# A change to a kernel

A Trainium2 kernel in raw Bass. Each change is traced through the code before it is run; then its result is given, and at the end why.

## The inputs

From the reference program:

~~~python
kernel_name = 'mk_seq_preln_d1_jaxref_r4_0c29ff'
_drawn_inputs = setup_inputs
def setup_inputs(seed: int=0):
    np.random.seed(seed)
    _w = jnp.asarray
    def _L0_attn_setup():
        import jax, jax.numpy as jnp
        import numpy as np
        B, S, D = (2, 512, 512)
        H, HD = (16, 128)
        RD = 64
        ND = HD - RD
        KVR, QR = (128, 256)
        BASE = 10000.0
        NEG = -1e+30
        def _apply_rope(t):
            half = RD // 2
            seq = t.shape[2]
            inv_freq = 1.0 / BASE ** (jnp.arange(half, dtype=jnp.float32) / half)
            ang = jnp.arange(seq, dtype=jnp.float32)[:, None] * inv_freq
            cos, sin = (jnp.cos(ang), jnp.sin(ang))
            t1, t2 = (t[..., :half], t[..., half:])
            return jnp.concatenate([t1 * cos - t2 * sin, t1 * sin + t2 * cos], axis=-1)
        key = jax.random.key(seed)
        ks = jax.random.split(key, 9)
        def w(k, shape):
            return jax.random.normal(k, shape, jnp.float32) * shape[0] ** (-0.5)
        return {'x': jax.random.normal(ks[0], (B, S, D), jnp.float32), 'Wq_down': w(ks[1], (D, QR)), 'Wq_up': w(ks[2], (QR, H * ND)), 'Wq_rope': w(ks[3], (QR, H * RD)), 'Wkv_down': w(ks[4], (D, KVR)), 'Wk_up': w(ks[5], (KVR, H * ND)), 'Wk_rope': w(ks[6], (D, H * RD)), 'Wv_up': w(ks[7], (KVR, H * HD)), 'Wo': w(ks[8], (H * HD, D))}
    _L0_attn_in = _L0_attn_setup()
    def _L0_ffn_setup():
        import jax, jax.numpy as jnp
        import numpy as np
        D_MODEL = 512
        D_EXPERT = 2048
        EPS = 1e-08
        def ternary_quant(w):
            scale = jnp.mean(jnp.abs(w)) + EPS
            q = jnp.clip(jnp.round(w / scale), -1.0, 1.0) * scale
            return w + jax.lax.stop_gradient(q - w)
        key = jax.random.key(seed)
        k_x, k_up, k_gate, k_down = jax.random.split(key, 4)
        std_in = 1.0 / np.sqrt(D_MODEL)
        std_exp = 1.0 / np.sqrt(D_EXPERT)
        return {'x': jax.random.normal(k_x, (4, 512, D_MODEL), dtype=jnp.float32), 'W_up': jax.random.normal(k_up, (D_EXPERT, D_MODEL), dtype=jnp.float32) * std_in, 'W_gate': jax.random.normal(k_gate, (D_EXPERT, D_MODEL), dtype=jnp.float32) * std_in, 'W_down': jax.random.normal(k_down, (D_MODEL, D_EXPERT), dtype=jnp.float32) * std_exp}
    _L0_ffn_in = _L0_ffn_setup()
    _d = {'L0_attn_x': _L0_attn_in['x'], 'L0_attn_Wq_down': _L0_attn_in['Wq_down'], 'L0_attn_Wq_up': _L0_attn_in['Wq_up'], 'L0_attn_Wq_rope': _L0_attn_in['Wq_rope'], 'L0_attn_Wkv_down': _L0_attn_in['Wkv_down'], 'L0_attn_Wk_up': _L0_attn_in['Wk_up'], 'L0_attn_Wk_rope': _L0_attn_in['Wk_rope'], 'L0_attn_Wv_up': _L0_attn_in['Wv_up'], 'L0_attn_Wo': _L0_attn_in['Wo'], 'L0_ffn_W_up': _L0_ffn_in['W_up'], 'L0_ffn_W_gate': _L0_ffn_in['W_gate'], 'L0_ffn_W_down': _L0_ffn_in['W_down']}
    _x0 = _d['L0_attn_x']
    _d['L0_attn_x'] = jax.random.normal(jax.random.fold_in(jax.random.key(seed), 1), (1, 2048, 512), dtype=_x0.dtype)
    del _x0
    return _d
def setup_inputs(seed=0):
    import zlib
    import numpy as np
    out = dict(_drawn_inputs(seed))
    spreads = {}
    factors = {}
    for name, (base, spread) in spreads.items():
        noise = np.random.default_rng([zlib.crc32(name.encode()), seed]).standard_normal(out[name].shape)
        drawn = base * np.exp(spread * noise) if base else spread * noise
        out[name] = jnp.asarray(drawn.astype(out[name].dtype))
    for name, factor in factors.items():
        out[name] = (out[name] * factor).astype(out[name].dtype)
    return out
~~~

## The kernel

This version passes the check below. Parts that the changes do not touch are left out, as marked.

~~~python
from contextlib import ExitStack
import numpy as np
import concourse.bass as bass
from concourse import mybir
ALU = mybir.AluOpType
ACT = mybir.ActivationFunctionType
AX_X = mybir.AxisListType.X
F32 = mybir.dt.float32
F32R = mybir.dt.float32r
BF16 = mybir.dt.bfloat16
P = 128
LN_EPS = 1e-5
# ... lines 13 to 15 left out
T, D = 2048, 512
H, HD, RD = 16, 128, 64
# ... lines 18 to 24 left out
CH = 512
NC = T // CH
TC = CH // P
PAIRS = H // 2
# ... lines 29 to 34 left out
def load_pair_weights(sp, hbm, pair_w, pair, loaded):
    cols = bass.ds(pair * P, P)
    for name, s0, k in (("Wq_rope", ROT_Q, KQ), ("Wk_rope", ROT_K, KD), ("Wq_up", PLAIN_Q, KQ), ("Wk_up", PLAIN_K, 1)):
        sp.dma_start(pair_w["raw"][:, s0:s0 + k, :],
                     hbm[name].rearrange("(k p) n -> p k n", p=P)[:, :, cols]).then_inc(loaded, 16)
def pair_views(pair_w, j):
    raw, (hi, lo) = pair_w["raw"], pair_w["split"][j]
# ... lines 42 to 47 left out
def latents(nc, hbm, keep, pair_w, xT, qlatT, kvT):
# ... lines 49 to 53 left out
    with ExitStack() as ctx:
        def sb(name, shape, dt=F32):
            return ctx.enter_context(nc.sbuf_tensor(name, shape, dt))
        def sem(name):
            return ctx.enter_context(nc.semaphore(name))
        x = sb("x", [P, NT, D])
        w_raw = sb("wlat_raw", [P, KD, QR + KVR])
        w = [sb(f"wlat_{n}", [P, KD, QR + KVR], F32R) for n in ("hi", "lo")]
# ... lines 62 to 67 left out
        x_loaded = [sem(f"x_loaded{i}") for i in range(NC)]
# ... lines 69 to 89 left out
        def lat(dst, m, c):
            cols = slice(c * CH, (c + 1) * CH)
# ... lines 92 to 96 left out
        def _(sp):
            for c in range(NC):
                rows = slice(TC * c, TC * (c + 1))
                sp.dma_start(x[:, rows, :], hbm["x"].rearrange("(t p) d -> p t d", p=P)[:, rows, :]
                             ).then_inc(x_loaded[c], 16)
                if c == 0:
                    sp.dma_start(w_raw[:, :, 0:QR],
                                 hbm["Wq_down"].rearrange("(k p) n -> p k n", p=P)).then_inc(wlat_loaded, 16)
                    sp.dma_start(w_raw[:, :, QR:QR + KVR],
                                 hbm["Wkv_down"].rearrange("(k p) n -> p k n", p=P)).then_inc(wlat_loaded, 16)
                    sp.dma_start(ident[:], hbm["ident"]).then_inc(ident_loaded, 16)
            load_pair_weights(sp, hbm, pair_w, 0, pair_loaded)
        @block.vector
        def _(dve):
# ... lines 111 to 114 left out
            def chunk_stats(c):
# ... lines 116 to 119 left out
                rows = slice(TC * c, TC * (c + 1))
                nc.vector.tensor_scalar(std[:, rows], mv[:, rows, 1], LN_EPS, None, ALU.add).then_inc(var_ready, 1)
                dve.wait_ge(std_ready, c + 1)
                nc.vector.reciprocal(rstd[:, rows], std[:, rows]).then_inc(rstd_ready if c else rstd_done, 1)
            for c in range(AHEAD):
# ... lines 125 to 127 left out
                if c == 0:
                    dve.wait_ge(rstd_done, 1)
                    for t in range(TC):
                        nc.vector.tensor_scalar(x[:, t, :], x[:, t, :], mv[:, t, 0:1], rstd[:, t:t + 1],
                                                ALU.subtract, ALU.mult).then_inc(xn_ready, 1)
            for c in range(NC + 2):
                for i in range(TC):
                    if c < NC:
                        t = TC * c + i
                        dve.wait_ge(xt_hi_ready, t + 1)
                        nc.vector.tensor_tensor(xT[1][:, :, t * P:(t + 1) * P],
                                                ps[:, t % 2, :].rearrange("p (k n) -> p k n", k=KD),
                                                xT[0][:, :, t * P:(t + 1) * P].bitcast(F32),
                                                ALU.subtract).then_inc(xt_lo_ready, 1)
                    if 1 <= c <= NC and i < NL:
                        dve.wait_ge(lat_hi_ready, NL * (c - 1) + i + 1)
                        nc.vector.scalar_tensor_tensor(lat(1, i, c - 1), ps[:, LAT0 + i, :], lat_scale(i),
                                                       lat(0, i, c - 1).bitcast(F32), ALU.mult,
                                                       ALU.subtract).then_inc(lat_lo_ready, 1)
# ... lines 147 to 156 left out
        def _(pool):
            pool.wait_ge(wlat_hi_ready, 1)
            nc.gpsimd.tensor_tensor(w[1][:], w_raw[:], w[0][:].bitcast(F32), ALU.subtract).then_inc(wlat_lo_ready, 1)
            for c in range(1, NC):
                pool.wait_ge(rstd_ready, c)
                for t in range(TC * c, TC * (c + 1)):
                    nc.gpsimd.tensor_scalar(x[:, t, :], x[:, t, :], mv[:, t, 0:1], rstd[:, t:t + 1],
                                            ALU.subtract, ALU.mult).then_inc(xn_ready, 1)
# ... lines 165 to 168 left out
        def _(act):
            def root(c):
                rows = slice(TC * c, TC * (c + 1))
                act.wait_ge(var_ready, c + 1)
                nc.scalar.activation(std[:, rows], std[:, rows], ACT.Sqrt).then_inc(std_ready, 1)
            for c in range(AHEAD):
                root(c)
                if c == 0:
                    act.wait_ge(wlat_loaded, 32)
                    nc.scalar.copy(w[0][:], w_raw[:]).then_inc(wlat_hi_ready, 1)
# ... lines 179 to 201 left out
        def _(pe):
# ... lines 203 to 239 left out
def heads_inputs(nc, hbm, keep, pair_w, xT, qlatT, kvT):
# ... lines 241 to 245 left out
    with ExitStack() as ctx:
        def sb(name, shape, dt=F32):
            return ctx.enter_context(nc.sbuf_tensor(name, shape, dt))
        def sem(name):
            return ctx.enter_context(nc.semaphore(name))
# ... lines 251 to 253 left out
        wvT = [sb(f"wvT_{n}", [P, 2, P], F32R) for n in ("hi", "lo")]
        wo_raw = sb("wo_raw", [P, 2, D])
        wo = [sb(f"wo_{n}", [P, 2, D], F32R) for n in ("hi", "lo")]
        wvo_out = sb("wvo_out", [P, 2, D])
        by_cos = sb("by_cos", [P, 2, CH])
        by_sin = sb("by_sin", [P, 2, CH])
        rot_out = sb("rot_out", [P, 2, CH])
        plain_out = sb("plain_out", [P, 2, CH])
        ps = ctx.enter_context(nc.psum_tensor("ps_proj", [P, 8, CH], F32))
        tables_loaded = sem("tables_loaded")
        w_loaded = sem("w_loaded")
        w_hi_ready = sem("w_hi_ready")
        w_lo_ready = sem("w_lo_ready")
        wo_hi_ready = sem("wo_hi_ready")
        wv_landed = sem("wv_landed")
        wv_turned = sem("wv_turned")
        wv_hi_ready = sem("wv_hi_ready")
# ... lines 271 to 277 stand in the diff
        multiplied = sem("multiplied")
# ... lines 279 to 290 stand in the diff
            heads = bass.ds(pair * 2, 2)
            load_pair_weights(sp, hbm, pair_w, pair, w_loaded)
            sp.dma_start(wv_raw[:], hbm["Wv_up"].rearrange("p (h n) -> p h n", n=P)[:, heads, :]
                         ).then_inc(w_loaded, 16)
            sp.dma_start(wo_raw[:], hbm["Wo"].rearrange("(h p) n -> p h n", p=P)[:, heads, :]
                         ).then_inc(w_loaded, 16)
        def split_hi(j):
            for raw, hi, _lo in pair_views(pair_w, j):
                last = nc.scalar.copy(hi, raw)
            last.then_inc(w_hi_ready, 1)
        def split_lo(j):
            for raw, hi, lo in pair_views(pair_w, j):
                last = nc.gpsimd.tensor_tensor(lo, raw, hi.bitcast(F32), ALU.subtract)
            last.then_inc(w_lo_ready, 1)
        block = ctx.enter_context(nc.Block())
        @block.sync
        def _(sp):
            sp.dma_start(cos[:], hbm["cos"]).then_inc(tables_loaded, 16)
            sp.dma_start(sin[:], hbm["sin"]).then_inc(tables_loaded, 16)
            with sp.Fori(0, PAIRS // 2) as i:
                for j in range(2):
                    pair = 2 * i + j
                    following = sp.snap((pair + 1) % PAIRS)
                    for c in range(NC):
                        toks = slice(c * CH, (c + 1) * CH)
                        for g in range(2):
                            sp.wait_ge(rot_done, PER_PAIR * j + 2 * c + g + 1)
                            sp.dma_start(hbm["rotT"][ROT[g][0], bass.ds(pair, 1), :, toks],
                                         rot_out[:, g, :]).then_inc(rot_stored[g], 16)
                        for g in range(2):
                            sp.wait_ge(plain_done, PER_PAIR * j + 2 * c + g + 1)
                            sp.dma_start(hbm["plainT"][PLAIN[g][0], bass.ds(pair, 1), :, toks],
                                         plain_out[:, g, :]).then_inc(plain_stored[g], 16)
# ... lines 324 to 326 left out
                    sp.dma_start(hbm["wvo"].rearrange("(h p) n -> p h n", p=P)[:, bass.ds(2 * following, 2), :],
                                 wvo_out[:]).then_inc(wvo_stored, 16)
# ... lines 329 to 332 left out
        def _(act):
            for s in (*plain_stored, wvo_stored):
                act.sem_inc(s, 16)
            with act.Fori(0, PAIRS // 2) as i:
                for j in range(2):
                    for c in range(NC):
                        if c == NC - 1:
                            act.wait_ge(wv_turned, j + 1)
                            nc.scalar.copy(wvT[0][:], ps[:, WV_BANK, 0:2 * P].rearrange("p (h n) -> p h n", h=2)
                                           ).then_inc(wv_hi_ready, 1)
                        for g in range(2):
                            act.wait_ge(plain_ready, PER_PAIR * j + 2 * c + g + 1)
                            act.wait_ge(plain_stored[g], 16)
                            act.sem_inc(plain_stored[g], -16)
                            nc.scalar.copy(plain_out[:, g, :], ps[:, PLAIN0 + g, :]).then_inc(plain_taken, 1)
# ... lines 348 to 350 left out
                        if c == 1:
                            act.wait_ge(w_loaded, 16 * NW * (j + 1))
                            act.sem_inc(wv_landed, 1)
                            split_hi(1 - j)
                            nc.scalar.copy(wo[0][:], wo_raw[:]).then_inc(wo_hi_ready, 1)
                    act.wait_ge(wvo_ready, j + 1)
                    act.wait_ge(wvo_stored, 16)
                    act.sem_inc(wvo_stored, -16)
                    nc.scalar.copy(wvo_out[:], ps[:, WVO0:WVO0 + 2, :]).then_inc(wvo_copied, 1)
                act.sem_inc(plain_ready, -2 * PER_PAIR)
                act.sem_inc(plain_taken, -2 * PER_PAIR)
# ... lines 362 to 369 stand in the diff
                pool.sem_inc(s, 16)
            with pool.Fori(0, PAIRS // 2) as i:
                for j in range(2):
                    for c in range(NC):
                        for g in range(2):
                            pool.wait_ge(multiplied, PER_PAIR * j + 2 * c + g + 1)
                            pool.wait_ge(rot_stored[g], 16)
                            pool.sem_inc(rot_stored[g], -16)
# ... lines 378 to 381 left out
                            pool.sem_inc(rot_done, 1)
                        if c == 1:
                            pool.wait_ge(w_hi_ready, j + 1)
                            split_lo(1 - j)
# ... lines 386 to 393 stand in the diff
            dve.sem_inc(products_free, 2)
            half = P // 2
            with dve.Fori(0, PAIRS // 2) as i:
                for j in range(2):
                    for c in range(NC):
                        toks = slice(c * CH, (c + 1) * CH)
                        if c == NC - 1:
                            dve.wait_ge(wv_hi_ready, j + 1)
                            nc.vector.tensor_tensor(wvT[1][:],
                                                    ps[:, WV_BANK, 0:2 * P].rearrange("p (h n) -> p h n", h=2),
                                                    wvT[0][:].bitcast(F32), ALU.subtract).then_inc(wv_lo_ready, 1)
# ... lines 405 to 424 left out
        def _(pe):
# ... lines 426 to 468 left out
QCH = 256
TPU = QCH // P
UPH = T // QCH
UNITS = 2 * UPH
PIECE = CH
RING = 4
SPLITS = 2 * NC + 1
def pieces(c):
    keys = (c + 1) * QCH
    return [(k, min(PIECE, keys - k)) for k in range(0, keys, PIECE)]
def attention_plan():
    steps = [(u, s) for u in range(UNITS) for s in range(u % UPH + 1)]
    first = [steps.index((u, 0)) for u in range(UNITS)]
    in_turn = {}
    for u in range(UNITS):
        n = u % UPH + 1
# ... lines 485 to 488 left out
    def soften(softmax, count):
        nonlocal softened
        for _ in range(min(count, len(softmax))):
            plan.append(softmax.pop(0))
            softened += 1
    for g in range(TPU * UNITS + 5):
        todo = in_turn.get(g, [])
        score, softmax, out = [], [], []
        if g < TPU * UNITS:
            u, t = divmod(g, TPU)
            score = [("scores", u, t, p) for p in range(len(pieces(u % UPH)))]
        if 0 < g <= TPU * UNITS:
            u, t = divmod(g - 1, TPU)
            softmax = [("exp", u, t, p) for p in range(len(pieces(u % UPH)))]
        if g >= 5:
            out = [("out", *divmod(g - 5, TPU))]
        at = []
        for p in range(len(score)):
            leaves = max(scored + p - RING + 1 - softened, 0)
            at.append(min(max(at[-1] + 1 if at else 0, leaves + 1 if leaves else 0), len(todo)))
        def score_next(k):
            nonlocal scored
            while score and at[0] <= k:
                soften(softmax, scored - RING + 1 - softened)
                plan.append(score.pop(0))
                at.pop(0)
                scored += 1
        if todo and todo[0] in first:
            score_next(0)
            plan.append(("turn", todo[0], *steps[todo[0]]))
            at = [max(x - 1, 0) for x in at]
        for k, n in enumerate(todo + [None]):
# ... lines 521 to 526 left out
            if n is not None:
                plan.append(("values", n, *steps[n]))
            if out:
                plan.append(out.pop(0))
            if n is not None and (n + 1 == len(steps) or n + 1 in first):
                plan.append(("sums", steps[n][0]))
        soften(softmax, len(softmax))
        j, c = divmod(g // TPU, UPH)
        k = TPU * (c - 2) + g % TPU
        if j < 2 and 0 <= k < SPLITS:
            plan.append(("split", j, k))
    return plan
def attention(nc, hbm, keep):
    y, kv, ident = keep["y"], keep["kv"], keep["ident"]
    plan = attention_plan()
    tile_pieces = [(u, t, p) for u in range(UNITS) for t in range(TPU) for p in range(len(pieces(u % UPH)))]
    NPIECES = len(tile_pieces)
    NSTEPS = sum(e[0] == "values" for e in plan)
    piece_no = {x: n for n, x in enumerate(tile_pieces)}
    with ExitStack() as ctx:
        def sb(name, shape, dt=F32):
            return ctx.enter_context(nc.sbuf_tensor(name, shape, dt))
        def sem(name):
            return ctx.enter_context(nc.semaphore(name))
        k_raw, q_raw, w_raw = sb("k_raw", [P, T]), sb("q_raw", [P, T]), sb("wvo_raw", [P, D])
        k = [[sb(f"k_{n}{j}", [P, T], F32R) for n in ("hi", "lo")] for j in range(2)]
        q = [[sb(f"q_{n}{j}", [P, T], F32R) for n in ("hi", "lo")] for j in range(2)]
        w = [[sb(f"wvo_{n}{j}", [P, D], F32R) for n in ("hi", "lo")] for j in range(2)]
        probs = sb("probs", [P, 2, TPU, T])
        turned = [sb(f"turned_{n}", [P, 2, 2, QCH], F32R) for n in ("hi", "lo")]
        o = [sb(f"o_{n}", [P, 2, QCH], F32R) for n in ("hi", "lo")]
        negmax = sb("negmax", [P, 2, RING])
        bias = sb("bias", [P, 2, TPU])
        sums = sb("sums", [P, 4, TPU, RING])
        total = sb("total", [P, 2, TPU])
        share = sb("share", [P, 2, TPU])
        mask_raw = sb("mask_raw", [P, TPU, QCH])
        mask = sb("mask", [P, TPU, QCH], BF16)
        identb = sb("identb", [P, P], BF16)
# ... lines 566 to 577 stand in the diff
        scores_ready = sem("scores_ready")
        max_done = sem("max_done")
        bias_ready = sem("bias_ready")
        exp_done = sem("exp_done")
# ... lines 582 to 593 left out
        def load_qk(sp, pair, head, n, toks, done):
            pr, raw = bass.ds(pair, 1), (q_raw, k_raw)[n]
            sp.dma_start(raw[0:ND, toks], hbm["plainT"][n, pr, ND * head:ND * (head + 1), toks]).then_inc(done, 16)
            for f in range(2):
                r = P // 2 * f + HALF * head
                sp.dma_start(raw[ND + HALF * f:ND + HALF * (f + 1), toks],
                             hbm["rotT"][n, pr, r:r + HALF, toks]).then_inc(done, 16)
        def load_wvo(sp, pair, head, done):
            sp.dma_start(w_raw[:], hbm["wvo"].rearrange("(q h p) n -> q h p n", h=2, p=P)[bass.ds(pair, 1), head, :, :]
                         ).then_inc(done, 16)
        def load_head(sp, pair, head):
            load_qk(sp, pair, head, 1, slice(0, T), k_loaded)
            load_qk(sp, pair, head, 0, slice(0, T), q_loaded)
            load_wvo(sp, pair, head, w_loaded)
        def split_views(j, n):
            if n == 2 * NC:
                return w_raw[:], w[j][0][:], w[j][1][:]
            raw, (hi, lo) = (q_raw, q[j]) if n % 2 else (k_raw, k[j])
            cols = slice(n // 2 * CH, (n // 2 + 1) * CH)
            return raw[:, cols], hi[:, cols], lo[:, cols]
        def split_hi(act, j, n, heads_before):
            if n in (0, 1, 2 * NC):
                loaded, loads = {0: (k_loaded, 3), 1: (q_loaded, 3), 2 * NC: (w_loaded, 1)}[n]
                act.wait_ge(loaded, 16 * loads * (heads_before + 1))
            raw, hi, _ = split_views(j, n)
            nc.scalar.copy(hi, raw).then_inc(split_hi_ready, 1)
        def split_lo(pool, j, n, before):
            pool.wait_ge(split_hi_ready, before + n + 1)
            raw, hi, lo = split_views(j, n)
            nc.gpsimd.tensor_tensor(lo, raw, hi.bitcast(F32), ALU.subtract).then_inc(split_ready, 1)
        block = ctx.enter_context(nc.Block())
        @block.sync
        def _(sp):
            for n in (1, 0):
                load_qk(sp, 0, 0, n, slice(0, CH), first_loaded[0])
# ... lines 629 to 639 stand in the diff
                    load_head(sp, i if j == 0 else sp.snap((i + 1) % PAIRS), 1 - j)
# ... lines 641 to 653 stand in the diff
                for j in range(2):
                    for n in range(SPLITS):
                        split_lo(pool, 1 - j, n, SPLITS * j)
                    pool.drain().then_inc(raw_free, 1)
# ... lines 658 to 663 stand in the diff
            with act.Fori(0, PAIRS) as i:
                for kind, *args in plan:
                    if kind == "split":
                        j, n = args
                        split_hi(act, 1 - j, n, j)
                    if kind == "exp":
                        u, t, p = args
                        n = piece_no[u, t, p]
                        first_key, keys = pieces(u % UPH)[p]
                        act.wait_ge(bias_ready, TPU * u + t + 1)
# ... lines 674 to 677 left out
                    if kind == "turn":
                        n, u, s = args
                        act.wait_ge(turn_ready, n + 1)
                        nc.scalar.copy(turned[0][:, n % 2], ps_turn[:, n % 2]).then_inc(turned_hi_ready, 1)
                    if kind == "sums":
                        u, = args
                        act.wait_ge(o_ready, u + 1)
                        nc.scalar.copy(o[0][:, u % 2, :], ps_o[:, u % 2, 0:QCH]).then_inc(o_hi_ready, 1)
                act.sem_inc(k_loaded, -96)
                act.sem_inc(q_loaded, -96)
                act.sem_inc(w_loaded, -32)
                act.sem_inc(bias_ready, -TPU * UNITS)
                act.sem_inc(turn_ready, -NSTEPS)
# ... lines 691 to 697 stand in the diff
                    if kind == "scores":
                        u, t, p = args
                        tile = pieces(u % UPH)
                        n = piece_no[u, t, p]
# ... lines 702 to 711 left out
                    if kind == "turn":
# ... lines 713 to 715 left out
                        nc.vector.tensor_tensor(turned[1][:, n % 2], ps_turn[:, n % 2],
                                                turned[0][:, n % 2].bitcast(F32),
                                                ALU.subtract).then_inc(turned_lo_ready, 1)
                    if kind == "sums":
                        u, = args
                        dve.wait_ge(o_hi_ready, u + 1)
                        nc.vector.tensor_tensor(o[1][:, u % 2, :], ps_o[:, u % 2, 0:QCH],
                                                o[0][:, u % 2, :].bitcast(F32), ALU.subtract).then_inc(o_lo_ready, 1)
                    if kind == "out":
                        u, t = args
                        dve.wait_ge(out_ready, TPU * u + t + 1)
                        if t == 0:
                            nc.vector.tensor_reduce(total[:, u % 2, :], sums[:, u % 4, :, 0:len(pieces(u % UPH))],
                                                    AX_X, ALU.add).then_inc(share_done, 1)
                            dve.wait_ge(share_done, 2 * u + 1)
# ... lines 731 to 736 stand in the diff
                dve.sem_inc(max_done, -maxima)
                dve.sem_inc(turned_hi_ready, -NSTEPS)
                dve.sem_inc(o_hi_ready, -UNITS)
                dve.sem_inc(out_ready, -TPU * UNITS)
                dve.sem_inc(share_done, -2 * UNITS)
        @block.tensor
# ... lines 743 to 748 stand in the diff
                for kind, *args in plan:
                    if kind == "scores":
                        u, t, p = args
                        j, c = divmod(u, UPH)
                        n = piece_no[u, t, p]
                        first_key, keys = pieces(c)[p]
                        row = TPU * c + t
                        if c % 2 == 0 and (t, p) == (0, 0):
                            pe.wait_ge(split_ready, SPLITS * j + c + 2)
                        pe.wait_ge(exp_done, n + 1)
                        diagonal = first_key + keys == (c + 1) * QCH
                        for m, (x, z) in enumerate(parts(0, 1)):
                            last = nc.tensor.matmul(ps_scores[:, n % RING, 0:keys], q[j][x][:, row * P:(row + 1) * P],
                                                    k[j][z][:, first_key:first_key + keys],
                                                    start=(m == 0), stop=(m == 2 and not diagonal))
                        if diagonal:
# ... lines 765 to 767 left out
                    if kind == "turn":
                        n, u, s = args
                        if s == 0:
                            pe.wait_ge(exp_done, RING + piece_no[u, TPU - 1, len(pieces(u % UPH)) - 1] + 1)
                        pe.wait_ge(turned_lo_ready, n + 1)
                        for kb in range(2):
                            for t in range(TPU):
# ... lines 775 to 778 left out
                    if kind == "values":
                        n, u, s = args
                        if s == 0:
                            pe.wait_ge(out_added, 1 + max(TPU * (u - 1), 0))
                        products = [(x, z, kb) for x, z in ((0, 0), (1, 0), (0, 1)) for kb in range(2)]
                        for m, (x, z, kb) in enumerate(products):
# ... lines 785 to 788 left out
                            last = nc.tensor.matmul(ps_o[:, u % 2, 0:QCH], kv[x][:, 2 * s + kb, :],
                                                    turned[z][:, n % 2, kb, :],
                                                    start=(s == 0 and m == 0),
                                                    stop=(s == u % UPH and m == len(products) - 1))
                        if s == u % UPH:
                            last.then_inc(o_ready, 1)
                    if kind == "out":
                        u, t = args
                        if t == 0 and u % UPH == 0:
                            pe.wait_ge(split_ready, SPLITS * (u // UPH + 1))
                        if t == 0:
                            pe.wait_ge(o_lo_ready, u + 1)
                        pe.wait_ge(out_added, TPU * u + t + 1)
                        for m, (x, z) in enumerate(parts(0, 1)):
                            last = nc.tensor.matmul(ps_o[:, u % 2, :], o[x][:, u % 2, t * P:(t + 1) * P], w[u // UPH][z][:],
                                                    start=(m == 0), stop=(m == 2))
                        last.then_inc(out_ready, 1)
                pe.sem_inc(split_ready, -2 * SPLITS)
# ... lines 807 to 810 left out
                pe.sem_inc(out_added, -TPU * UNITS)
ET = E // P
QUARTERS = 4
def ternary_weights(nc, hbm, keep, ffn):
    y, ident = keep["y"], keep["ident"]
    wT, scale, mv, rstd = ffn["wT"], ffn["scale"], ffn["mv"], ffn["rstd"]
    QW = D * E // P // QUARTERS
    sources = (hbm["W_up"].rearrange("(r p) n -> p r n", p=P),
               hbm["W_gate"].rearrange("(r p) n -> p r n", p=P),
               hbm["W_down"].rearrange("(r p) n -> p r n", p=P))
    with ExitStack() as ctx:
        def sb(name, shape, dt=F32):
            return ctx.enter_context(nc.sbuf_tensor(name, shape, dt))
        def sem(name):
            return ctx.enter_context(nc.semaphore(name))
        raw = [sb(f"ternary_raw{m}", [P, QUARTERS, QW]) for m in range(2)]
# ... lines 827 to 836 left out
        loaded = [[sem(f"ternary_loaded{b}{q}") for q in range(QUARTERS)] for b in range(2)]
# ... lines 838 to 853 left out
        def _(sp):
            for m in range(3):
                for q in range(QUARTERS):
# ... lines 857 to 859 left out
                    sp.dma_start(raw[m % 2][:, q, :].rearrange("p (r n) -> p r n", r=n),
                                 sources[m][:, n * q:n * (q + 1), :]).then_inc(loaded[m % 2][q], 16)
        @block.gpsimd
        def _(pool):
            nc.gpsimd.memset(ones[:], 1.0).then_inc(ones_ready, 1)
        @block.scalar
        def _(act):
            nc.scalar.copy(identb[:], ident[:]).then_inc(identb_ready, 1)
            act.wait_ge(var_ready, 1)
            nc.scalar.activation(std[:], std[:], ACT.Sqrt).then_inc(std_ready, 1)
            def abs_sum(m, q):
                act.wait_ge(loaded[m % 2][q], 16 * (m // 2 + 1))
# ... lines 872 to 877 left out
            for m in range(3):
                for q in range(QUARTERS):
                    if m < 2:
                        abs_sum(m + 1, q)
                    for b in range(4):
# ... lines 883 to 889 left out
                        nc.scalar.copy(put, turned).then_inc(signs_copied, 1)
# ... lines 891 to 894 left out
        def _(dve):
# ... lines 896 to 903 left out
            for m in range(3):
# ... lines 905 to 915 left out
                for q in range(QUARTERS):
# ... lines 917 to 923 left out
                    nc.vector.scalar_tensor_tensor(signs[:, n % 2, :], raw[m % 2][:, q, :], bound[:, m, 0:1], below,
                                                   ALU.is_gt, ALU.subtract).then_inc(signs_ready, 1)
        @block.tensor
        def _(pe):
            pe.wait_ge(ones_ready, 1)
            pe.wait_ge(identb_ready, 1)
            for m in range(3):
# ... lines 931 to 933 left out
                for q in range(QUARTERS):
                    n = QUARTERS * m + q
                    pe.wait_ge(signs_ready, n + 1)
                    for b in range(4):
                        if n:
                            pe.wait_ge(signs_copied, 4 * (n - 1) + b + 1)
                        for r in range(4):
                            at = (r * D + b * P) if m < 2 else (4 * b + r) * P
# ... lines 942 to 944 left out
def feed_forward(nc, hbm, keep, ffn, out):
# ... lines 946 to 949 left out
    with ExitStack() as ctx:
        def sb(name, shape, dt=F32):
            return ctx.enter_context(nc.sbuf_tensor(name, shape, dt))
        def sem(name):
            return ctx.enter_context(nc.semaphore(name))
        xn = sb("xn3", [P, 2, D])
        hT = [sb(f"hT_{n}", [P, 2, KD, CH], F32R) for n in ("hi", "lo")]
        gated = sb("gated", [P, CH])
        hidden = sb("hidden", [P, CH])
        hid = [sb(f"hidden_{n}", [P, 2, CH], F32R) for n in ("hi", "lo")]
# ... lines 960 to 984 left out
        def _(dve):
            def normalise(chunk, t):
                row = bass.ds(chunk * TC + t, 1)
                nc.vector.tensor_scalar(xn[:, t % 2, :], y[:, row, :], mv[:, row, 0], rstd[:, row],
                                        ALU.subtract, ALU.mult).then_inc(xn_ready, 1)
            def h_low(slot, t, count):
                dve.wait_ge(h_hi_ready, count)
                nc.vector.tensor_tensor(h_tile(1, slot, t), turned(), h_tile(0, slot, t).bitcast(F32),
                                        ALU.subtract).then_inc(h_lo_ready, 1)
# ... lines 994 to 999 left out
            with dve.Fori(0, NC) as i:
                following, slot = dve.snap((i + 1) % NC), dve.snap((i + 1) % 2)
                for e in range(ET):
# ... lines 1003 to 1009 left out
                    nc.vector.tensor_tensor(hid[1][:, e % 2, :], hidden[:], hid[0][:, e % 2, :].bitcast(F32),
                                            ALU.subtract).then_inc(hid_lo_ready, 1)
# ... lines 1012 to 1028 left out
        def _(sp):
# ... lines 1030 to 1037 left out
        def _(act):
            def h_high(slot, t, count):
                act.wait_ge(turn_ready, count)
                nc.scalar.copy(h_tile(0, slot, t), turned()).then_inc(h_hi_ready, 1)
# ... lines 1042 to 1044 left out
            with act.Fori(0, NC) as i:
                slot = act.snap((i + 1) % 2)
                for e in range(ET):
# ... lines 1048 to 1051 left out
                    nc.scalar.copy(hid[0][:, e % 2, :], hidden[:]).then_inc(hid_hi_ready, 1)
# ... lines 1053 to 1058 left out
        def _(pe):
# ... lines 1060 to 1104 left out
def program(nc, hbm, out):
    hbm["plainT"] = nc.dram_tensor("plainT", [2, PAIRS, P, T], F32, kind="Internal").ap()
    hbm["rotT"] = nc.dram_tensor("rotT", [2, PAIRS, P, T], F32, kind="Internal").ap()
    hbm["wvo"] = nc.dram_tensor("wvo", [H * P, D], F32, kind="Internal").ap()
    def sb(owner, name, shape, dt=F32):
        return owner.enter_context(nc.sbuf_tensor(name, shape, dt))
    def two(owner, name, shape):
        return [sb(owner, f"{name}_{n}", shape, F32R) for n in ("hi", "lo")]
    with ExitStack() as ctx:
        keep = {"ident": sb(ctx, "ident", [P, P])}
        place = nc.sbuf_base
        keep["y"] = sb(ctx, "y", [P, NT, D])
        qlatT = [nc.alloc_sbuf_tensor_at(f"qlatT_{n}", [P, KQ, T], F32R, offset=place + i * KQ * T * 4)
# ... lines 1118 to 1123 stand in the diff
                          "split": [two(c2, f"pair{j}", [P, NSL, P]) for j in range(2)]}
                latents(nc, hbm, keep, pair_w, xT, qlatT, kvT)
                heads_inputs(nc, hbm, keep, pair_w, xT, qlatT, kvT)
            attention(nc, hbm, keep)
# ... lines 1128 to 1130 left out
        ternary_weights(nc, hbm, keep, ffn)
        feed_forward(nc, hbm, keep, ffn, out)
def constants():
# ... lines 1134 to 1138 left out
    query = np.arange(QCH).reshape(TPU, P).T[:, :, None]
# ... lines 1140 to 1142 left out
def kernel(**inputs):
# ... lines 1144 to 1151 left out
    hbm = {n: nc.dram_tensor(f"in_{n}", a.shape, mybir.dt.from_np(a.dtype), kind="ExternalInput").ap()
# ... lines 1153 to 1157 left out
~~~

## The check

Each version is built for the chip and then run in the instruction-level simulator with its race detector on. The run must end, and the outputs must be finite and agree with the reference within bounds. A version can fail by a data race, a semaphore race, a deadlock, NaN or inf, wrong values, a read of memory that it has not written, or a refusal by the build. The simulator fills memory that was never written with NaN and refuses most reads of bytes that still belong to an earlier tile.

## Change 1, to the kernel above

~~~diff
--- before.py
+++ after.py
@@ -271,7 +271,7 @@
         wv_lo_ready = sem("wv_lo_ready")
         wvo_ready = sem("wvo_ready")
         wvo_copied = sem("wvo_copied")
-        wvo_stored = sem("wvo_stored")
+        rot_stored, plain_stored, wvo_stored = (keep[f"{n}_stored"] for n in ("rot", "plain", "wvo"))
         rot_ready = sem("rot_ready")
         rot_bank_free = sem("rot_bank_free")
         rot_taken = sem("rot_taken")
@@ -279,12 +279,10 @@
         rot_summed = sem("rot_summed")
         products_free = sem("products_free")
         rot_done = sem("rot_done")
-        rot_stored = [sem(f"rot_stored{i}") for i in range(2)]
         plain_ready = sem("plain_ready")
         plain_bank_free = sem("plain_bank_free")
         plain_taken = sem("plain_taken")
         plain_done = sem("plain_done")
-        plain_stored = [sem(f"plain_stored{i}") for i in range(2)]
         NW = PAIR_LOADS + 2
         PER_PAIR = 2 * NC
         def load_weights(sp, pair):
@@ -362,8 +360,6 @@
                 act.sem_inc(w_loaded, -2 * 16 * NW)
                 act.sem_inc(wv_turned, -2)
                 act.sem_inc(wvo_ready, -2)
-            for s in (*plain_stored, wvo_stored):
-                act.wait_ge(s, 16)
         @block.gpsimd
         def _(pool):
             for s in rot_stored:
@@ -386,8 +382,6 @@
                 pool.sem_inc(multiplied, -2 * PER_PAIR)
                 pool.sem_inc(rot_summed, -2 * PER_PAIR)
                 pool.sem_inc(w_hi_ready, -2)
-            for s in rot_stored:
-                pool.wait_ge(s, 16)
         @block.vector
         def _(dve):
             dve.wait_ge(tables_loaded, 32)
@@ -566,12 +560,13 @@
         ps_scores = ctx.enter_context(nc.psum_tensor("ps_scores", [P, RING, PIECE], F32))
         ps_turn = ctx.enter_context(nc.psum_tensor("ps_turn", [P, 2, 2, QCH], F32))
         ps_o = ctx.enter_context(nc.psum_tensor("ps_o", [P, 2, D], F32))
-        y_loaded = sem("y_loaded")
+        y_loaded = [sem(f"y_loaded{m}") for m in range(NC)]
         mask_loaded = sem("mask_loaded")
         mask_ready = sem("mask_ready")
         k_loaded, q_loaded, w_loaded = sem("k_loaded"), sem("q_loaded"), sem("wvo_loaded")
         first_loaded = [sem(f"first_loaded{i}") for i in range(3)]
         first_hi_done = sem("first_hi_done")
+        chunk_hi_ready, chunk_lo_ready = sem("chunk_hi_ready"), sem("chunk_lo_ready")
         raw_free = sem("raw_free")
         split_hi_ready = sem("split_hi_ready")
         split_ready = sem("split_ready")
@@ -629,11 +624,13 @@
             sp.dma_start(mask_raw[:], hbm["mask"]).then_inc(mask_loaded, 16)
             for n in (1, 0):
                 load_qk(sp, 0, 0, n, slice(CH, T), first_loaded[1])
+            for s in (*keep["rot_stored"], *keep["plain_stored"], keep["wvo_stored"]):
+                sp.wait_ge(s, 16)
             load_wvo(sp, 0, 0, first_loaded[2])
-            for m in range(4):
-                sp.dma_start(y[:, 4 * m:4 * m + 4, :],
-                             hbm["x"].rearrange("(t p) d -> p t d", p=P)[:, 4 * m:4 * m + 4, :]
-                             ).then_inc(y_loaded, 16)
+            for m in range(NC):
+                rows = slice(TC * m, TC * (m + 1))
+                sp.dma_start(y[:, rows, :], hbm["x"].rearrange("(t p) d -> p t d", p=P)[:, rows, :]
+                             ).then_inc(y_loaded[m], 16)
             with sp.Fori(0, PAIRS) as i:
                 for j in range(2):
                     sp.wait_ge(raw_free, j + 1)
@@ -641,13 +638,13 @@
                 sp.sem_inc(raw_free, -2)
         @block.gpsimd
         def _(pool):
-            for n in range(SPLITS):
-                for at, part, loads in ((0, 0, 6), (2, 1, 6), (2 * NC, 2, 1)):
+            for n in range(2, SPLITS):
+                for at, part, loads in ((2, 1, 6), (2 * NC, 2, 1)):
                     if n == at:
                         pool.wait_ge(first_loaded[part], 16 * loads)
                 raw, hi, lo = split_views(0, n)
                 nc.gpsimd.tensor_copy(hi, raw).then_inc(first_hi_done, 1)
-                pool.wait_ge(first_hi_done, n + 1)
+                pool.wait_ge(first_hi_done, n - 1)
                 nc.gpsimd.tensor_tensor(lo, raw, hi.bitcast(F32), ALU.subtract).then_inc(split_ready, 1)
             pool.drain().then_inc(raw_free, 1)
             with pool.Fori(0, PAIRS) as i:
@@ -658,6 +655,10 @@
                 pool.sem_inc(split_hi_ready, -2 * SPLITS)
         @block.scalar
         def _(act):
+            act.wait_ge(first_loaded[0], 16 * 6)
+            for n in range(2):
+                raw, hi, _ = split_views(0, n)
+                nc.scalar.copy(hi, raw).then_inc(chunk_hi_ready, 1)
             act.wait_ge(mask_loaded, 16)
             nc.scalar.copy(mask[:], mask_raw[:])
             nc.scalar.copy(identb[:], ident[:]).then_inc(mask_ready, 1)
@@ -691,7 +692,10 @@
                 act.sem_inc(o_ready, -UNITS)
         @block.vector
         def _(dve):
-            dve.wait_ge(y_loaded, 64)
+            for n in range(2):
+                dve.wait_ge(chunk_hi_ready, n + 1)
+                raw, hi, lo = split_views(0, n)
+                nc.vector.tensor_tensor(lo, raw, hi.bitcast(F32), ALU.subtract).then_inc(chunk_lo_ready, 1)
             with dve.Fori(0, PAIRS) as i:
                 maxima = 0
                 for kind, *args in plan:
@@ -731,6 +735,8 @@
                             nc.vector.reciprocal(share[:, u % 2, :], total[:, u % 2, :]).then_inc(share_done, 1)
                             dve.wait_ge(share_done, 2 * u + 2)
                         row = TPU * (u % UPH) + t
+                        if u < UPH and row % TC == 0:
+                            dve.wait_ge(y_loaded[row // TC], 16)
                         nc.vector.scalar_tensor_tensor(y[:, row, :], ps_o[:, u % 2, :], share[:, u % 2, t:t + 1], y[:, row, :],
                                                        ALU.mult, ALU.add).then_inc(out_added, 1)
                 dve.sem_inc(scores_ready, -NPIECES)
@@ -743,6 +749,8 @@
         def _(pe):
             pe.wait_ge(mask_ready, 1)
             pe.sem_inc(exp_done, RING)
+            pe.wait_ge(chunk_lo_ready, 2)
+            pe.sem_inc(split_ready, 2)
             pe.sem_inc(turned_lo_ready, 2)
             pe.sem_inc(out_added, 1)
             with pe.Fori(0, PAIRS) as i:
@@ -1118,6 +1126,9 @@
                  for i, n in enumerate(("hi", "lo"))]
         with ExitStack() as c1:
             keep["kv"] = two(c1, "kv", [P, NT, KVR])
+            for n in ("rot", "plain"):
+                keep[f"{n}_stored"] = [c1.enter_context(nc.semaphore(f"{n}_stored{g}")) for g in range(2)]
+            keep["wvo_stored"] = c1.enter_context(nc.semaphore("wvo_stored"))
             with ExitStack() as c2:
                 xT, kvT = two(c2, "xT", [P, KD, T]), two(c2, "kvT", [P, T])
                 pair_w = {"raw": sb(c2, "pair_raw", [P, NSL, P]),
~~~

### Trace

1. The diff, in order.
- `heads_inputs`: `wvo_stored`, `rot_stored` and `plain_stored` now come from `keep`.
- Scalar tail: `for s in (*plain_stored, wvo_stored): act.wait_ge(s, 16)` is removed.
- Pool tail: `pool.wait_ge(s, 16)` over `rot_stored` is removed.
- `attention`: `y_loaded` becomes four semaphores; `chunk_hi_ready` and `chunk_lo_ready` are new.
- Sync: the five store waits now stand before `load_wvo(sp, 0, 0, ...)`; the `y` loads get one semaphore each.
- Pool prologue: splits 0 and 1 go away, leaving n = 2..8.
- Scalar: copies `hi` for splits 0 and 1. Vector: subtracts `lo` for them, and its `y_loaded` wait moves to the accumulation.
- PE: waits `chunk_lo_ready` for 2 and adds 2 to `split_ready`.
- `program`: the five semaphores are created in `c1`.

2. Store semaphores, counts. Scalar and Pool seed +16 each, and every use waits for 16, subtracts 16, and is followed by a store that adds 16. After the last use one store's 16 is outstanding on each. `sp.wait_ge(s, 16)` therefore waits for exactly the last store. The subtractions belong to the earlier phase, and the semaphores live in `c1`, which encloses both phases. The counts close.

3. Does an early load read DRAM that is not yet stored? The loads before the moved waits are of pair 0 in `plainT` and `rotT`. Pair 0's stores were already consumed by the Scalar and Pool waits for later chunks; only pair 7, chunk 3 is outstanding. In `wvo`, the last store has `following = (7 + 1) % 8 = 0`, so it writes pair 0, and `load_wvo` reads pair 0 only after `sp.wait_ge(s, 16)`. The DRAM side closes.

4. Do the outstanding stores still read SBUF that the next phase writes? `rot_out`, `plain_out` and `wvo_out` die with the `ExitStack` of `heads_inputs`, and `attention` allocates from the base of `c2`. Offsets from that base, in bytes per partition, if the allocator is a stack:
- `xT` is 2 × 32768 = 65536 and `kvT` is 16384. The nine weight slices printed (2 + 4 + 2 + 1) give 4608 for `raw` and 18432 for `split`. The next phase's buffers begin at 104960.
- Lines 251 to 253 are left out; they must hold `cos`, `sin` and `wv_raw`, probably 8192 + 8192 + 1024. Then `wvT` 2048, `wo_raw` 4096 and `wo` 8192 put `wvo_out` at 136704 to 140800, `rot_out` at 148992 and `plain_out` at 153088.
- `attention`: the raw buffers end at 18432, `k` at 51200, `q` at 83968, `w` at 92160, `probs` at 124928, `turned` at 133120, `o` at 137216. After the small statistics, `mask_raw` starts near 137450, and `identb` ends near 140800.

So `rot_out` and `plain_out` appear clear, but `mask_raw`, `mask` and `identb` appear to fall within `wvo_out`. The line `sp.dma_start(mask_raw[:], hbm["mask"])` is issued before the new wait on `wvo_stored`. Being on the same queue as the `wvo` store gives no help: the Trainium skill's DMA page says only the completion semaphore orders two DMAs. This is a probable race, resting on sizes in three unseen lines.

5. The prologue split, producers. Scalar waits `first_loaded[0]` for 96, which is the six loads of chunk 0 (three for k, three for q). `split_views(0, 0)` is k columns 0:512 and n = 1 is q columns 0:512, so all bytes are written. Vector waits `chunk_hi_ready` for 1 then 2 and subtracts in SBUF, which is legal. The Pool loop for n = 2 waits `first_loaded[1]` for 96, covering columns 512:2048, and n = 8 waits `first_loaded[2]`. `first_hi_done` reaches 1 at n = 2 and 7 at n = 8, matching `n - 1`. Closes.

6. `split_ready`. Pool adds 7 and PE adds 2 after `chunk_lo_ready` reaches 2, giving 9 = SPLITS. The wait at c = 0 is for 2, which PE's own earlier add already guarantees together with the chunk-0 data. At c = 2 the wait is for 4, which needs two Pool adds (n = 2, 3). At c = 6 it is 8, needing n = 7. The final subtraction of 18 matches 9 for each of two heads. Closes.

7. `raw_free`: does it still mean that the raw buffers are free? In the old code Pool did all nine splits, so `pool.drain().then_inc(raw_free, 1)` covered every read of `k_raw`, `q_raw` and `w_raw`. Now the reads of columns 0:512 are on Scalar (`nc.scalar.copy(hi, raw)`) and Vector (`nc.vector.tensor_tensor(lo, raw, ...)`).
- Sync's first trip: `sp.wait_ge(raw_free, j + 1)` with j = 0 waits for 1, which is Pool's prologue drain.
- It then runs `load_head(sp, i ..., 1)`, whose `slice(0, T)` writes columns 0:2048 of both raw buffers, including 0:512.
- Pool's path to that drain waits `first_loaded[1]`, `first_loaded[2]` and its own `first_hi_done`. None comes from Scalar or Vector.
- Sync's other waits are the five store semaphores of the previous phase. `chunk_lo_ready` is waited only by PE, and nothing PE does leads to `raw_free` before this load.

Hence no chain orders Vector's or Scalar's reads of `k_raw[:, 0:512]` and `q_raw[:, 0:512]` before head 1's DMA overwrites them. Pool's drain flushes only Pool. The seven slow Pool pairs make the overwrite usually late, but that is time, not order. All lines of this chain are printed, so the finding does not depend on hidden code.

8. On later heads, does the same gap recur? `split_lo` waits `split_hi_ready`, which Scalar adds after each copy, so Pool's drain carries Scalar's reads as well. Only the prologue lost the edge.

9. `y_loaded`. `row = TPU * (u % UPH) + t`; with TC = 4, rows 0, 4, 8, 12 wait indices 0..3, and rows ascend in head 0. The four sems stay at 16 on later trips, so no hang. `y` shares its place with `qlatT`, whose readers belong to the earlier phase. PE's wait for `chunk_lo_ready` depends only on Scalar and Vector, which depend only on loads, so no cycle appears.

10. Weighing. The count changes hold and no deadlock is visible. Step 7 is an unordered read against a DMA write on every schedule; step 4 is a second probable one, met earlier if the layout is as added up. Both are of the same kind. The forecast is a data race on SBUF: first possibly the mask load over `wvo_out`, and in any case head 1's load over the raw chunk still owned by Scalar and Vector.

Verdict before the run: it fails with a data race (chance of passing: 7 in 100).

### Result

The version failed with a data race.

~~~text
RaceCondition: Single-core race (core 0)
WRITE(k_raw) without proper synchronization with prior op READ(k_raw) which is Activation instruction #153, but this WRITE is only synchronized with Activation instructions through #152. The current op is SDMA packets on HWDGE queue of SP (qSPDynamicHW) engines 0,1,2,3,4,5,6,7,8,9,10,11,12,13,14,15 (#215 on engine 0).
Prior Instruction I-1738 : ACT TensorCopy wait:S[first_loaded0]>=96 out=[dt.float32r@k_hi0_set:[[2048, 128], [1, 512]]] in=[dt.float32@k_raw_set:[[2048, 128], [1, 512]]]  update:S[chunk_hi_ready]++1
Current Instruction I-1595 :  SP DMACopy out=[dt.float32@k_raw_set:[[2048, 64], [1, 2048]], R64[SP_bcreg0_lo:SP_bcreg0_hi]] in=[dt.float32@plainT_set:R[SP_tmp_1593][[2048, 64], [1, 2048]], R64[SP_bcreg0_lo:SP_bcreg0_hi]] queue=qSPDynamicHW mode=Copy oob_is_err=True cce_op=AluOpType.bypass single_packet=False ant_dge_precooked=False  update:S[k_loaded]+=16
~~~

## Trying a fix

Step 7 found this: Activation instruction #153, the `k_hi0` copy of `k_raw` that raises `chunk_hi_ready`, is unordered before SP's `k_raw` load that raises `k_loaded`. The repair can carry Scalar's and Vector's reads into `raw_free`; `chunk_lo_ready` at 2 covers both engines and both buffers.

~~~diff
--- before.py
+++ after.py
@@ -647,4 +647,5 @@
                 pool.wait_ge(first_hi_done, n - 1)
                 nc.gpsimd.tensor_tensor(lo, raw, hi.bitcast(F32), ALU.subtract).then_inc(split_ready, 1)
+            pool.wait_ge(chunk_lo_ready, 2)
             pool.drain().then_inc(raw_free, 1)
             with pool.Fori(0, PAIRS) as i:
~~~

Both Vector subtractions must finish before `raw_free` rises, and each follows its Scalar copy, so head 1's load is ordered after all prologue reads. `chunk_lo_ready` reaches 2 and is never lowered, and Vector and Scalar need nothing from Pool there, so no cycle arises. What remains is a hidden fault: the mask load over `wvo_out`, or the two sources of `split_ready`. Both are met before the reported load, which speaks against them. Chance of passing: 85 in 100.

The patched version passed the check.

The pass confirms the missing order and the cure: the waited count of 2 puts both of Vector's subtractions, and through them Scalar's copies, before `raw_free`. Neither hidden fault named in the forecast was reported; that does not settle the unseen layout, and the version was not run on a chip. The forecast's "Both are met before the reported load" holds only for the mask load, which Sync issues earlier: nothing orders all of PE's waits on `split_ready` before that load, so only the passing run speaks for them. Pool's prologue drain now also waits for Vector, so that independence is given up. A wait on Sync before its `Fori` would serve as well.

## Why change 1 failed

Before the change Pool did all nine first splits, so its in-order stream and `pool.drain().then_inc(raw_free, 1)` covered every prologue read of the raw buffers. The rule comes from the code and the message: a DMA that overwrites, issued by Sync as here, needs a semaphore chain from each compute engine that reads the bytes.

A chip has no such order either: the Trainium skill's architecture page says that engines synchronize only through semaphores. Seven Pool splits make the early overwrite improbable, so the harm is a timing hazard, not run on a chip.

The trace in hindsight. Step 7 decided it, and step 6's counts hold.

Step 4 rested on left-out lines 251 to 253 and an assumed stack allocator. Both runs got past the mask load, and the patched version passed with that load still before the store waits, so the "probable race" was not borne out. The offsets stay unverified. Its remark that the same queue "gives no help" is also too strong: within one ring a later packet's write comes after an earlier packet's read, which is the case of a mask load over a buffer that a store reads. Across rings there is no such order. Step 10's "met earlier" did not occur.

To carry over. When part of a buffer's reads moves to another engine, check that the semaphore releasing the buffer to its next writer still follows those reads; a drain on the old engine covers only that engine's own work and what it has waited for.
